# A change to a kernel

A Trainium2 kernel in Tile for eight cores. Each change is traced through the code before it is run; then its result is given, and at the end why.

## The inputs

From the reference program:

~~~python
kernel_name = 'mk_seq_preln_d1_jaxref_r8_8ba3ef'
~~~

The reference program's inputs, by name, type and shape, before any split over the cores:

~~~text
L0_attn_x: bfloat16 [4, 1024, 128]
L0_attn_Wq: bfloat16 [128, 128]
L0_attn_bq: bfloat16 [128]
L0_attn_Wk: bfloat16 [128, 128]
L0_attn_bk: bfloat16 [128]
L0_attn_Wv: bfloat16 [128, 128]
L0_attn_bv: bfloat16 [128]
L0_attn_Wo: bfloat16 [128, 128]
L0_attn_bo: bfloat16 [128]
L0_ffn_Wg: bfloat16 [128, 8]
L0_ffn_Ws1: bfloat16 [128, 256]
L0_ffn_Ws3: bfloat16 [128, 256]
L0_ffn_Ws2: bfloat16 [256, 128]
L0_ffn_We1: bfloat16 [8, 128, 256]
L0_ffn_We3: bfloat16 [8, 128, 256]
L0_ffn_We2: bfloat16 [8, 256, 128]
~~~

## The kernel

This version passes the check below.

~~~python
from contextlib import ExitStack
import ml_dtypes
import numpy as np
from concourse import bass, mybir
BF = mybir.dt.bfloat16
FH = mybir.dt.float16
F32 = mybir.dt.float32
ACT = mybir.ActivationFunctionType
ALU = mybir.AluOpType
ENG = mybir.EngineType
EPS = 1e-5
H, NS = 16, 4
SAFE = 39000.0
Y_LAG = 7
LEAD = 3
SCALE = 1.0 / float(np.sqrt(8.0))
def input_shard_spec():
    return {"L0_attn_x": (("core_a", "core_b"), None, None)}
def kernel(tc, ins, outs):
    nc = tc.nc
    out = outs[0]
    x = ins["L0_attn_x"]
    par = nc.gpsimd.partition_id() & 1
    par_pe = {}
    k = np.arange(128)[:, None]
    i = np.arange(64)[None, :]
    masks = np.stack([np.where(k <= 2 * i + p, 1.0, 0.0) for p in range(2)], 0).astype(ml_dtypes.bfloat16)
    mask_d = nc.inline_tensor(masks, name="causal_masks")
    c = np.arange(256)[None, :]
    keeps = np.stack([np.where(c <= 2 * k + p, 1.0, 0.0) for p in range(2)], 0).astype(ml_dtypes.bfloat16)
    keep_d = nc.inline_tensor(keeps, name="causal_keep")
    k_scr = nc.dram_tensor("k_scr", [128, 1024], FH)
    q_scr = nc.dram_tensor("q_scr", [128, NS * 128], FH)
    v_scr = nc.dram_tensor("v_scr", [H, 1024, 8], BF)
    hm = np.zeros((128, H, 128), np.float16)
    for h in range(H):
        hm[8 * h : 8 * h + 8, h, :] = 1.0
    hm_d = nc.inline_tensor(hm, name="head_masks")
    with ExitStack() as st:
        cp = st.enter_context(tc.sbuf_pool(name="const", bufs=1))
        wk = st.enter_context(tc.sbuf_pool(name="work", bufs=2))
        pp = st.enter_context(tc.sbuf_pool(name="probs", bufs=12))
        sm = st.enter_context(tc.sbuf_pool(name="small", bufs=4))
        psA = st.enter_context(tc.psum_pool(name="psA", bufs=1))
        ps_stack = st.enter_context(ExitStack())
        psS = ps_stack.enter_context(tc.psum_pool(name="psS", bufs=3))
        psF = []
        tl = st.enter_context(tc.sbuf_pool(name="tail", bufs=14))
        sl = st.enter_context(tc.sbuf_pool(name="slow", bufs=1))
        x4 = st.enter_context(tc.sbuf_pool(name="x2", bufs=1))
        x_sb = cp.tile([128, 8, 128], BF, name="x_sb")
        xv = x[0].rearrange("(s p) d -> p s d", p=128)
        identt = cp.tile([128, 128], BF, name="ident")
        idht = cp.tile([128, 128], FH, name="idh")
        ident, idh = identt[:], idht[:]
        wraw = cp.tile([128, 4, 128], BF, name="wraw")
        bqk = cp.tile([128, 2], BF, name="bqk")
        hmask = cp.tile([128, H, 128], FH, name="hmask")
        bvo = cp.tile([128, 2, 128], BF, name="bvo")
        cmask = cp.tile([128, 64], BF, name="cmask")
        xq = cp.tile([128, NS, 128], BF, name="xq")
        wg = cp.tile([128, 8], BF, name="wg")
        w1 = cp.tile([128, 9, 256], BF, name="w1")
        w3 = cp.tile([128, 9, 256], BF, name="w3")
        w2 = cp.tile([128, 9, 2, 128], BF, name="w2")
        def attn_in(nm):
            return ins["L0_attn_" + nm]
        def ffn_in(nm):
            return ins["L0_ffn_" + nm]
        nc.sync.dma_start(out=x_sb[:, 0:2, :], in_=xv[:, 0:2, :])
        nc.scalar.dma_start(out=wraw[:, 0, :], in_=attn_in("Wq")[:, :])
        nc.sync.dma_start(out=wraw[:, 1, :], in_=attn_in("Wk")[:, :])
        nc.sync.dma_start(out=bqk[:, 0:1], in_=attn_in("bq")[:, None])
        nc.sync.dma_start(out=bqk[:, 1:2], in_=attn_in("bk")[:, None])
        nc.sync.dma_start(out=x_sb[:, 2:4, :], in_=xv[:, 2:4, :])
        nc.sync.dma_start(out=hmask[:, 0:8, :], in_=hm_d[:, 0:8, :])
        nc.sync.dma_start(out=hmask[:, 8:16, :], in_=hm_d[:, 8:16, :])
        nc.sync.dma_start(out=wraw[:, 2, :], in_=attn_in("Wv")[:, :])
        nc.sync.dma_start(out=bvo[:, 0, :], in_=attn_in("bv")[None, :].to_broadcast([128, 128]))
        nc.sync.dma_start(out=x_sb[:, 4:8, :], in_=xv[:, 4:8, :])
        nc.sync.dma_start(out=wraw[:, 3, :], in_=attn_in("Wo")[:, :])
        nc.sync.dma_start(out=bvo[:, 1, :], in_=attn_in("bo")[None, :].to_broadcast([128, 128]))
        nc.sync.dma_start(out=wg[:], in_=ffn_in("Wg")[:, :])
        nc.sync.dma_start(out=w1[:, 8, :], in_=ffn_in("Ws1")[:, :])
        nc.sync.dma_start(out=w3[:, 8, :], in_=ffn_in("Ws3")[:, :])
        nc.sync.dma_start(out=w2[:, 8], in_=ffn_in("Ws2").rearrange("(c f) d -> f c d", f=128))
        nc.sync.dma_start(out=w1[:, 0:8, :], in_=ffn_in("We1").rearrange("e d f -> d e f"))
        nc.sync.dma_start(out=w3[:, 0:8, :], in_=ffn_in("We3").rearrange("e d f -> d e f"))
        for c in range(2):
            nc.sync.dma_start(out=w2[:, 0:8, c, :], in_=ffn_in("We2").rearrange("e (c f) d -> c f e d", f=128)[c])
        nhalf = cp.tile([128, 8], F32, name="nhalf")
        inv_e = cp.tile([128, 8], F32, name="inv_e")
        qall = cp.tile([128, NS, 128], FH, name="qall")
        ones = cp.tile([128, 128], FH, name="ones")
        same_head = cp.tile([128, 128], FH, name="same_head")
        aslow = cp.tile([128, NS, H, 8], FH, name="aslow")
        flag = cp.tile([128, 1], mybir.dt.int32, name="flag")
        aall = cp.tile([128, NS, H, 8], FH, name="aall")
        vaug = cp.tile([128, 8, H, 9], BF, name="vaug")
        bqkf = cp.tile([128, 2], F32, name="bqkf")
        wT = cp.tile([128, 3, 128], BF, name="wT")
        woT = cp.tile([128, 128], FH, name="woT")
        epst = cp.tile([128, 1], F32, name="epst")
        xn = cp.tile([128, 8, 128], FH, name="xn")
        xT = cp.tile([128, 8, 128], FH, name="xT")
        kT = cp.tile([128, 8, 128], FH, name="kT")
        qm = [cp.tile([128, H, 128], FH, name=f"qm{j}") for j in range(NS)]
        mv = cp.tile([128, 8, 2], F32, name="mv")
        rstd = cp.tile([128, 8], F32, name="rstd")
        xb = cp.tile([128, NS, 128], F32, name="xb")
        osb = [cp.tile([128, 128], BF, name=f"osb{j}") for j in range(NS)]
        every = [cp.tile([128, 8, 128], BF, name=f"every{j}") for j in range(NS)]
        xTq = xT[:].rearrange("p s t -> p (s t)").rearrange("p (j i t) -> p j i t", j=NS, t=2)
        sched = ExitStack()
        sched.enter_context(tc.manual_schedule(engines={ENG.PE, ENG.Activation, ENG.DVE, ENG.Pool}))
        def bn(src, mvt):
            stt = sm.tile([128, 6], F32, name="bnst")
            nc.vector.bn_stats(stt[:], src)
            nc.vector.bn_aggr(mvt, stt[:])
        sts = {}
        def p_stats1(j):
            sts[j] = sm.tile([128, 2, 6], F32, name="bnst2")
            for n in range(2):
                nc.vector.bn_stats(sts[j][:, n, :], x_sb[:, 2 * j + n, :])
        def p_stats2(j):
            for n in range(2):
                nc.vector.bn_aggr(mv[:, 2 * j + n, :], sts[j][:, n, :])
        def p_stats(j):
            p_stats1(j)
            p_stats2(j)
        def p_rstd_pool(j):
            sl = slice(2 * j, 2 * j + 2)
            ve = sm.tile([128, 2], F32, name="ve")
            nc.vector.tensor_scalar_add(ve[:], mv[:, sl, 1], EPS)
            nc.gpsimd.tensor_tensor(rstd[:, sl], ve[:], nhalf[:, 0:2], ALU.pow)
        def p_xn(j, eng):
            for s in (2 * j, 2 * j + 1):
                eng.tensor_scalar(xn[:, s, :], x_sb[:, s, :], mv[:, s, 0:1], rstd[:, s : s + 1], ALU.subtract, ALU.mult)
        def p_slot():
            return psA.tile([128, 512], F32, tag="misc", name="pro")
        def p_xT_mm(j, slot=None):
            pt = (p_slot() if slot is None else slot)[:, 0:128].bitcast(FH).rearrange("p (s t) -> p s t", s=2)
            for s in (2 * j, 2 * j + 1):
                nc.tensor.transpose(pt[:, s - 2 * j, :], xn[:, s, :], idh)
            return pt
        def p_xT_cp(j, pt):
            nc.vector.tensor_copy(xT[:, 2 * j : 2 * j + 2, :], pt)
        def p_qk_mm(j, slot=None):
            pk = (p_slot() if slot is None else slot)
            nc.tensor.matmul(pk[:, 0:128], wT[:, 0, :], xTq[:, j, :, bass.ds(par_pe[0], 1)], start=True, stop=True)
            nc.tensor.matmul(pk[:, 256:512], wT[:, 1, :], xT[:, 2 * j : 2 * j + 2, :], start=True, stop=True)
            return pk
        def p_qk_cp(j, pk):
            nc.vector.tensor_scalar_add(qall[:, j, :], pk[:, 0:128], bqkf[:, 0:1])
        def p_kT(j, pk, eng):
            kp = pk[:, 256:512].rearrange("p (s t) -> p s t", s=2)
            kt = kT[:, 2 * j : 2 * j + 2, :]
            if eng is nc.scalar:
                nc.scalar.activation(kt, kp, ACT.Identity, bias=bqkf[:, 1:2])
            else:
                eng.tensor_scalar_add(kt, kp, bqkf[:, 1:2])
        def p_qm(j, eng, h0, n):
            eng.tensor_tensor(qm[j][:, h0 : h0 + n, :], qall[:, j, :].unsqueeze(1).to_broadcast([128, n, 128]), hmask[:, h0 : h0 + n, :], ALU.mult)
        def p_v_mm(j, slot=None):
            pv_ = (p_slot() if slot is None else slot)[:, 256:512].rearrange("p (s t) -> p s t", s=2)
            for s in (2 * j, 2 * j + 1):
                nc.tensor.matmul(pv_[:, s - 2 * j, :], xT[:, s, :], wT[:, 2, :], start=True, stop=True)
            return pv_
        def p_v_cp(j, pv_):
            for s in (2 * j, 2 * j + 1):
                nc.vector.tensor_tensor(
                    vaug[:, s, :, 0:8],
                    pv_[:, s - 2 * j, :].rearrange("p (h d) -> p h d", h=H),
                    bvo[:, 0, :].rearrange("p (h d) -> p h d", h=H),
                    ALU.add,
                )
        def p_wT_mm(n, slot=None):
            pw = (p_slot() if slot is None else slot)[:, 128:192].bitcast(BF)
            nc.tensor.transpose(pw, wraw[:, n, :], ident)
            return pw
        def p_wT_cp(n, pw):
            nc.vector.tensor_copy(woT[:] if n == 3 else wT[:, n, :], pw)
        units = []
        for j in range(NS):
            order = [2 * j, 2 * j + 1] + list(range(2 * j))
            for kb in order:
                if kb == 2 * j + 1:
                    units.append((j, kb, list(range(16)), 64))
                else:
                    units.append((j, kb, list(range(8)), 0))
                    units.append((j, kb, list(range(8, 16)), 0))
        n_u = len(units)
        s_tiles, p_tiles, pv_t = {}, {}, {}
        last_of = {j: max(u for u in range(n_u) if units[u][0] == j) for j in range(NS)}
        pv_left = {j: sum(len(un[2]) for un in units if un[0] == j) for j in range(NS)}
        pv_first = {j: True for j in range(NS)}
        def e_qk(u):
            j, kb, heads, c0 = units[u]
            n = len(heads)
            s = psS.tile([128, 1024], F32, tag="S", name="S")
            s_tiles[u] = s
            for g in range(2):
                hs = heads[g * n // 2 : (g + 1) * n // 2]
                nc.tensor.matmul(
                    s[:, 512 * g : 512 * (g + 1)], kT[:, kb, :], qm[j][:, hs[0] : hs[-1] + 1, c0:128], start=True, stop=True
                )
        def e_exp(u):
            j, kb, heads, c0 = units[u]
            n, w = len(heads), 128 - c0
            p = pp.tile([128, n, w], BF, tag="P", name="P")
            p_tiles[u] = p
            nc.scalar.activation(p[:], s_tiles.pop(u)[:].rearrange("p (h q) -> p h q", h=n), ACT.Exp, scale=SCALE)
            if kb >= 2 * j:
                for g in range(0, n, 8):
                    ph = p[:, g : g + 8, 0:64]
                    nc.gpsimd.tensor_tensor(ph, ph, cmask[:].unsqueeze(1).to_broadcast([128, 8, 64]), ALU.mult)
        def e_pv(u):
            j, kb, heads, c0 = units[u]
            if j not in pv_t:
                pv_t[j] = psA.tile([128, H, 9], F32, tag="pv", name="pv")
            p = p_tiles.pop(u)
            for a, h in enumerate(heads):
                pv_left[j] -= 1
                nc.tensor.matmul(
                    pv_t[j][c0:128, h, :], p[:, a, :], vaug[:, kb, h, :], start=pv_first[j], stop=pv_left[j] == 0, skip_group_check=True
                )
                pv_first[j] = False
        x1s, x2Ts, ys = {}, {}, {}
        def normalise(j):
            pv = pv_t[j]
            rl = sm.tile([128, H], F32, name="rl")
            return [
                lambda: nc.vector.reciprocal(rl[:], pv[:, :, 8]),
                lambda: nc.vector.tensor_tensor(aall[:, j], pv[:, :, 0:8], rl[:].unsqueeze(2).to_broadcast([128, H, 8]), ALU.mult),
            ]
        gates, wlast, scaled_Ts = {}, [], []
        def e_gate(key):
            gates[key][0] -= 1
            if gates[key][0]:
                return
            _, pg, ex = gates.pop(key)
            nc.scalar.activation(ex[:], pg[:, :, 0:2], ACT.Exp, scale=-1.0)
        def g_slot_post(js, tag, last):
            n, j0 = len(js), js[0]
            def bank(shape, dt, name):
                return psA.tile(shape, dt, tag=tag, name=name)
            def small(shape, name):
                return sm.tile(shape, F32, name=name + str(n))
            yield [lambda: patch(j0, n)]
            pt = bank([128, n, 128], FH, "pat")
            for i in range(n):
                nc.tensor.transpose(pt[:, i, :], aall[:, j0 + i].rearrange("p h d -> p (h d)"), idh)
            yield None
            aT = wk.tile([128, n, 128], FH, name=f"aT{n}")
            yield [lambda: nc.vector.tensor_copy(aT[:], pt[:])]
            po = bank([128, n, 128], F32, "po")
            for i in range(n):
                nc.tensor.matmul(po[:, i, :], aT[:, i, :], woT[:], start=True, stop=True)
            yield None
            x1 = x4.tile([128, n, 128], F32, name=f"x1_{n}")
            mv2 = small([128, n, 2], "mv2")
            stt = small([128, n, 6], "bnst")
            ve = small([128, n], "ve2")
            for i in range(n):
                x1s[j0 + i] = x1[:, i, :]
            yield (
                [lambda: nc.vector.tensor_tensor(x1[:], po[:], xb[:, j0 : j0 + n, :], ALU.add)]
                + [lambda i=i: nc.vector.bn_stats(stt[:, i, :], x1[:, i, :]) for i in range(n)]
                + [lambda i=i: nc.vector.bn_aggr(mv2[:, i, :], stt[:, i, :]) for i in range(n)]
                + [lambda: nc.vector.tensor_scalar_add(ve[:], mv2[:, :, 1], EPS)]
            )
            r2 = small([128, n], "r2")
            nc.gpsimd.tensor_tensor(r2[:], ve[:], nhalf[:, 0:n], ALU.pow)
            yield None
            if not last:
                yield []
                yield None
            if not last:
                yield []
                yield None
            xn2 = wk.tile([128, n, 128], FH, name=f"xn2_{n}")
            yield [
                lambda i=i: nc.vector.tensor_scalar(
                    xn2[:, i, :], x1[:, i, :], mv2[:, i, 0:1], r2[:, i : i + 1], ALU.subtract, ALU.mult
                )
                for i in range(n)
            ]
            pt2 = bank([128, n, 128], FH, "pt2")
            for i in range(n):
                nc.tensor.transpose(pt2[:, i, :], xn2[:, i, :], idh)
            yield None
            x2T = x4.tile([128, n, 9, 128], FH, name=f"x2T{n}")
            for i in range(n):
                x2Ts[j0 + i] = x2T[:, i]
            yield [lambda: nc.vector.tensor_copy(x2T[:, :, 8, :], pt2[:])]
            pg = bank([128, n, 8], F32, "pg")
            for i in range(n):
                nc.tensor.matmul(pg[:, i, :], x2T[:, i, 8, :], wg[:], start=True, stop=True)
            yield None
            ex = small([128, n, 2], "ex")
            m8 = small([128, n, 8], "m8")
            mt = small([128, n, 8], "mt")
            rest = small([128, n, 8], "rest")
            keep = small([128, n, 8], "keep")
            k0 = small([128, n, 8], "k0")
            k1 = small([128, n, 8], "k1")
            den = small([128, n], "den")
            rden = small([128, n], "rden")
            wgt = sm.tile([128, n, 8], F32 if last else FH, name=f"wgt{n}")
            lg = small([128, n, 8], "lg")
            def wide(t, c):
                return t[:, :, c : c + 1].to_broadcast([128, n, 8])
            first = [lambda: nc.vector.tensor_copy(lg[:], pg[:])]
            first += [lambda i=i: nc.vector.max(m8[:, i, :], lg[:, i, :]) for i in range(n)]
            if last:
                first.append(lambda: nc.gpsimd.tensor_tensor(ex[:, 0], inv_e[:, 0:2], m8[:, 0, 0:2], ALU.pow))
            else:
                gates[tag] = [2, m8, ex]
            first += [lambda: nc.vector.memset(mt[:, :, 2:8], 3.0e38), lambda: nc.vector.tensor_copy(mt[:, :, 0:2], m8[:, :, 0:2])]
            first += [lambda i=i: nc.vector.match_replace(rest[:, i, :], mt[:, i, :], lg[:, i, :], -3.0e38) for i in range(n)]
            first += [
                lambda: nc.vector.tensor_tensor(keep[:], lg[:], rest[:], ALU.is_gt),
                lambda: nc.vector.tensor_tensor(k0[:], lg[:], wide(m8, 0), ALU.is_equal),
                lambda: nc.vector.tensor_tensor(k0[:], k0[:], keep[:], ALU.mult),
                lambda: nc.vector.tensor_tensor(k1[:], keep[:], k0[:], ALU.subtract),
            ]
            if last:
                for i in range(0, len(first), 2):
                    yield first[i : i + 2]
                    yield None
            else:
                yield first
                yield None
            if not last:
                yield []
                yield None
            ops = [
                lambda: nc.vector.tensor_scalar(ex[:], ex[:], 1.0e37, 1.0, ALU.min, ALU.add),
                lambda: nc.vector.tensor_tensor(den[:], ex[:, :, 0], ex[:, :, 1], ALU.add),
                *([lambda: nc.vector.tensor_scalar_mul(den[:], den[:], 3.0)] if last else []),
                lambda: nc.vector.tensor_tensor(k0[:], k0[:], wide(ex, 1), ALU.mult),
                lambda: nc.vector.tensor_tensor(k1[:], k1[:], wide(ex, 0), ALU.mult),
                lambda: nc.vector.reciprocal(rden[:], den[:]),
                lambda: nc.vector.tensor_tensor(k0[:], k0[:], k1[:], ALU.add),
                lambda: nc.vector.tensor_tensor(wgt[:], k0[:], rden[:].unsqueeze(2).to_broadcast([128, n, 8]), ALU.mult),
            ]
            if last:
                wlast.append(wgt)
                for i in range(0, len(ops), 2):
                    yield ops[i : i + 2]
                    yield None
                return
            xs = [x4.tile([128, 8, 128], FH, name=f"xs{i}") for i in range(n)]
            def scaled(i, c, eng):
                es = slice(4 * c, 4 * c + 4)
                eng.tensor_tensor(
                    xs[i][:, es, :],
                    xn2[:, i, :].unsqueeze(1).to_broadcast([128, 4, 128]),
                    wgt[:, i, es].unsqueeze(2).to_broadcast([128, 4, 128]),
                    ALU.mult,
                )
            def half(i, c, pt3):
                nc.vector.tensor_copy(x2T[:, i, 4 * c : 4 * c + 4, :], pt3[:, 4 * c : 4 * c + 4, :])
            def scaled_T(i):
                if i < 2:
                    pt3 = bank([128, 8, 128], FH, "pt3")
                else:
                    pt3 = psF[0].tile([128, 8, 128], FH, tag="J", bufs=5, name="pt3")
                for e in range(8):
                    nc.tensor.transpose(pt3[:, e, :], xs[i][:, e, :], idh)
                return [lambda c=c: half(i, c, pt3) for c in range(2)]
            yield ops
            yield None
            yield [lambda c=c: scaled(0, c, nc.vector) for c in range(2)] + [
                lambda i=i, c=c: scaled(i, c, nc.gpsimd) for i in range(1, n) for c in range(2)
            ]
            scaled_Ts.extend(lambda i=i: scaled_T(i) for i in range(n))
            yield None
        def mm_h(o, j, e):
            for f in range(2):
                nc.tensor.matmul(o[:, f, :], w1[:, e, 128 * f : 128 * f + 128], x2Ts[j][:, 8, :], start=True, stop=True)
        def mm_g(o, j, e):
            for f in range(2):
                nc.tensor.matmul(o[:, f, :], w3[:, e, 128 * f : 128 * f + 128], x2Ts[j][:, 8 if j == NS - 1 else e, :], start=True, stop=True)
        jobs = [(j, 8) for j in range(NS - 2)] + [(j, e) for j in range(NS - 2) for e in range(8)]
        order = [8] + list(range(8))
        mix = [NS - 1] * LEAD + [NS - 2, NS - 1] * (9 - LEAD) + [NS - 2] * LEAD
        left = {NS - 2: list(order), NS - 1: list(order)}
        jobs += [(j, left[j].pop(0)) for j in mix]
        j_tiles, j_silu, j_prod = {}, {}, {}
        def f_hg(k):
            s = psF[0].tile([128, 2, 2, 128], F32, tag="J", bufs=5, name="hg")
            j_tiles[k] = s
            mm_h(s[:, 0], *jobs[k])
            mm_g(s[:, 1], *jobs[k])
        def f_silu(k):
            a = tl.tile([128, 2, 128], BF, tag="tsilu", name="tsilu")
            j_silu[k] = a
            nc.scalar.activation(a[:], j_tiles[k][:, 0], ACT.Silu)
        def f_prod(k):
            b = tl.tile([128, 2, 128], BF, tag="tprod", name="tprod")
            j_prod[k] = b
            if k in on_pool:
                gs = tl.tile([128, 2, 128], BF, tag="tgate", name="tgate")
                nc.scalar.copy(gs[:], j_tiles.pop(k)[:, 1])
                nc.gpsimd.tensor_tensor(b[:], gs[:], j_silu.pop(k)[:], ALU.mult)
            else:
                nc.vector.tensor_tensor(b[:], j_tiles.pop(k)[:, 1], j_silu.pop(k)[:], ALU.mult)
        def y_at(j, e):
            if j < NS - 1 or e == 8:
                if "all" not in y_t:
                    y_t["all"] = psA.tile([128, NS, 128], F32, tag="misc", name="yall")
                return "all", y_t["all"][:, j, :]
            c = e % 2
            if c not in y_t:
                if c:
                    y_t[c] = psF[0].tile([128, 4, 128], F32, tag="Y", bufs=1, name="ylast1")
                else:
                    y_t[c] = psA.tile([128, 4, 128], F32, tag="pv", name="ylast0")
            return e, y_t[c][:, e // 2, :]
        def f_y(k):
            j, e = jobs[k]
            b = j_prod.pop(k)
            key, dst = y_at(j, e)
            first = final = True
            if key == "all":
                y_left[0] -= 1
                first, final = key not in y_open, not y_left[0]
                y_open.add(key)
            for f in range(2):
                nc.tensor.matmul(dst, b[:, f, :], w2[:, e, f, :], start=first and f == 0, stop=final and f == 1, skip_group_check=True)
        acc = {}
        def f_out(k):
            j, e = jobs[k]
            if j == NS - 1:
                src = y_at(j, e)[1]
                sc = 1.0 / 3.0 if e == 8 else wlast[0][:, 0, e : e + 1]
                lane = e % 2
                dst = tl.tile([128, 128], F32, tag="acc", name="acc")
                if e == 1:
                    nc.vector.tensor_scalar(dst[:], src, sc, None, ALU.mult)
                else:
                    prev = x1s[j] if e == 8 else acc[lane][:]
                    nc.vector.scalar_tensor_tensor(dst[:], src, sc, prev, ALU.mult, ALU.add)
                acc[lane] = dst
                if e == 7:
                    nc.vector.tensor_tensor(osb[j][:], acc[0][:], acc[1][:], ALU.add)
                    send(j)
            elif e == 7:
                nc.vector.scalar_tensor_tensor(osb[j][:], y_t["all"][:, j, :], 1.0 / 3.0, x1s[j], ALU.mult, ALU.add)
                send(j)
        y_t, y_open = {}, set()
        y_left = [sum(j < NS - 1 or e == 8 for j, e in jobs)]
        on_pool = {k for k in range(len(jobs) - 4) if k % 2}
        def stage(name, queue):
            r = pe_phase(name, queue)
            if state[name] == "dve" and queue:
                r = pe_phase(name, queue)
            return r
        def phase2():
            while posts:
                for op in stage("posts", posts):
                    op()
                for key in list(gates):
                    e_gate(key)
            for dl, v in sorted(pend_pv):
                if v == n_u - 1:
                    ps_stack.close()
                    psF.append(st.enter_context(tc.psum_pool(name="psF", bufs=1, reuse_waits="tile")))
                    ops = scaled_Ts[0]()
                    f_hg(0)
                    for op in ops:
                        op()
                e_pv(v)
            tail = [g_slot_post([NS - 1], "pv", True)]
            state["tail"] = "dve"
            n_j = len(jobs)
            for op in normalise(NS - 1):
                op()
            done_y = done_out = 0
            k = 0
            while done_out < n_j:
                outs_ready = done_y
                for _ in range(2):
                    if done_y < n_j and (done_y <= k - Y_LAG or k >= n_j):
                        f_y(done_y)
                        done_y += 1
                if 1 <= k < n_j:
                    f_hg(k)
                chain, chain3 = [], []
                if k % 2 == 0:
                    chain3 = stage("tail", tail)
                if k in (2, 12):
                    chain = scaled_Ts[1 if k == 2 else 2]()
                if k < n_j:
                    f_silu(k)
                while done_out < outs_ready:
                    f_out(done_out)
                    done_out += 1
                for op in chain3:
                    op()
                if k < n_j:
                    f_prod(k)
                for op in chain:
                    op()
                k += 1
        ov = out.rearrange("b (j p t) d -> j p b t d", j=NS, t=2)
        def send(j):
            inc = cc.remote_dma_broadcast_einops(every[j][:], osb[j][:], remote_sem=cc.sems[j], repeat="R p f -> S p R f")
            cc.wait_inc(cc.sems[j], inc, acquire=[every[j][:]])
            nc.sync.dma_start(out=ov[j], in_=every[j][:].rearrange("p (b t) d -> p b t d", t=2))
        cc = st.enter_context(tc.collective(replica_groups=[list(range(8))], shared_outs=[e[:] for e in every], sems=NS))
        warm = cp.tile([128, 512], FH, name="warm")
        par_pe[0] = nc.tensor.partition_id() & 1
        nc.vector.memset(warm[:], 0.0)
        nc.vector.memset(epst[:], EPS)
        nc.gpsimd.memset(ident, 1.0)
        nc.gpsimd.affine_select(ident, ident, pattern=[[-1, 128]], compare_op=ALU.is_equal, fill=0.0, base=0, channel_multiplier=1)
        nc.gpsimd.tensor_copy(idh, ident)
        nc.gpsimd.memset(nhalf[:], -0.5)
        nc.gpsimd.memset(inv_e[:], float(np.exp(-1.0)))
        nc.gpsimd.dma_start(out=cmask[:], in_=mask_d[bass.ds(par, 1), :, :].rearrange("o k i -> (o k) i"))
        nc.gpsimd.tensor_copy(bqkf[:], bqk[:])
        wps = psA.tile([128, 512], F32, tag="pv", name="wps")
        def warm_up(n, w=512):
            for _ in range(n):
                nc.tensor.matmul(wps[:, 0:w], warm[:, 0:128], warm[:, 0:w], start=True, stop=True)
        warm_up(4)
        p_stats(0)
        sd = sm.tile([128, 2], F32, name="sd")
        nc.scalar.activation(sd[:], mv[:, 0:2, 1], ACT.Sqrt, bias=epst[:])
        nc.vector.reciprocal(rstd[:, 0:2], sd[:])
        pw = psS.tile([128, 2, 128], BF, tag="S", name="pwqk")
        for n in range(2):
            nc.tensor.transpose(pw[:, n, :], wraw[:, n, :], ident)
        warm_up(7, 128)
        nc.scalar.copy(wT[:, 0:2, :], pw[:])
        nc.scalar.preload_act_table(ACT.Exp)
        p_xn(0, nc.vector)
        p_stats1(1)
        pt = p_xT_mm(0)
        warm_up(4, 128)
        p_xT_cp(0, pt)
        p_stats2(1)
        p_rstd_pool(1)
        nc.gpsimd.memset(vaug[:, :, :, 8:9], 1.0)
        nc.gpsimd.memset(ones[:], 1.0)
        nc.gpsimd.tensor_copy(same_head[:].rearrange("p (h d) -> p h d", d=8), hmask[:, :, 0:8])
        nc.gpsimd.dma_start(
            out=xq[:], in_=x[0].rearrange("(j p t) d -> p j t d", p=128, t=2)[:, :, bass.ds(par, 1), :].rearrange("p j t d -> p j (t d)")
        )
        pk = p_qk_mm(0)
        warm_up(4)
        p_qk_cp(0, pk)
        p_kT(0, pk, nc.scalar)
        p_qm(0, nc.vector, 0, 4)
        p_qm(0, nc.vector, 4, 4)
        e_qk(0)
        p_xn(1, nc.vector)
        pt = p_xT_mm(1)
        p_qm(0, nc.vector, 8, 8)
        e_qk(1)
        p_xT_cp(1, pt)
        pk1 = p_qk_mm(1)
        p_stats(2)
        p_rstd_pool(2)
        p_qk_cp(1, pk1)
        p_qm(1, nc.vector, 0, 4)
        p_qm(1, nc.vector, 4, 4)
        def slow_attention():
            gp, ve = nc.gpsimd, nc.vector
            bad = nc.values_load(flag[0:1, 0:1], engines=[ENG.Pool, ENG.DVE, ENG.SP], min_val=0, max_val=1)
            with tc.If(bad > 0):
                keep = sl.tile([128, 256], BF, name="skeep")
                gp.dma_start(out=keep[:], in_=keep_d[bass.ds(par, 1), :, :].rearrange("o k i -> (o k) i"))
                neg = sl.tile([128, 256], F32, name="sneg")
                ve.tensor_scalar(neg[:], keep[:], 9.0e15, -9.0e15, ALU.mult, ALU.add)
                nc.sync.dma_start(out=k_scr[:, :], in_=kT[:].rearrange("p s t -> p (s t)"))
                nc.sync.dma_start(out=q_scr[:, :], in_=qall[:].rearrange("p j i -> p (j i)"))
                for s in range(8):
                    nc.sync.dma_start(out=v_scr[:, 128 * s : 128 * s + 128, :].rearrange("h k d -> k h d"), in_=vaug[:, s, :, 0:8])
                for j in range(NS):
                    n = 256 * (j + 1)
                    qt = sl.tile([128, 128], FH, name="sqt")
                    nc.sync.dma_start(out=qt[:], in_=q_scr[:, 128 * j : 128 * j + 128].rearrange("d i -> i d"))
                    for h0 in range(0, H, 4):
                        sc = sl.tile([128, 4, 1024], F32, name="ssc")
                        m = sl.tile([128, 4], F32, name="sm")
                        l = sl.tile([128, 4], F32, name="sl")
                        oc = sl.tile([128, NS, 32], F32, name="soc")
                        o = sl.tile([128, 32], F32, name="so")
                        for c in range(j + 1):
                            ks = slice(256 * c, 256 * c + 256)
                            big = sl.tile([128, 32, 256], F32, name="sbig")
                            for d0 in (0, 16):
                                kb = sl.tile([128, 16, 256], FH, tag="skv", name="skb")
                                r0 = 8 * h0 + d0
                                nc.sync.dma_start(out=kb[:], in_=k_scr[r0 : r0 + 16, ks].unsqueeze(0).to_broadcast([128, 16, 256]))
                                qh = qt[:, r0 : r0 + 16].unsqueeze(2).to_broadcast([128, 16, 256])
                                gp.tensor_tensor(big[:, d0 : d0 + 16, :], kb[:], qh, ALU.mult)
                            ve.tensor_reduce(
                                sc[:, :, ks], big[:].rearrange("p (h d) k -> p h k d", d=8), mybir.AxisListType.X, ALU.add
                            )
                        gp.tensor_scalar_mul(sc[:, :, 0:n], sc[:, :, 0:n], SCALE)
                        dg = sc[:, :, n - 256 : n]
                        gp.tensor_tensor(dg, dg, keep[:].unsqueeze(1).to_broadcast([128, 4, 256]), ALU.mult)
                        gp.tensor_tensor(dg, dg, neg[:].unsqueeze(1).to_broadcast([128, 4, 256]), ALU.add)
                        ve.tensor_reduce(m[:], sc[:, :, 0:n], mybir.AxisListType.X, ALU.max)
                        mb = m[:].unsqueeze(2).to_broadcast([128, 4, n])
                        gp.tensor_tensor(sc[:, :, 0:n], mb, sc[:, :, 0:n], ALU.subtract)
                        gp.tensor_tensor(sc[:, :, 0:n], inv_e[:, 0:1].unsqueeze(2).to_broadcast([128, 4, n]), sc[:, :, 0:n], ALU.pow)
                        ve.tensor_reduce(l[:], sc[:, :, 0:n], mybir.AxisListType.X, ALU.add)
                        ve.reciprocal(l[:], l[:])
                        for c in range(j + 1):
                            ks = slice(256 * c, 256 * c + 256)
                            big = sl.tile([128, 32, 256], F32, name="sbig")
                            for i in range(4):
                                vb = sl.tile([128, 256, 8], BF, tag="skv", name="svb")
                                nc.sync.dma_start(out=vb[:], in_=v_scr[h0 + i, ks, :].unsqueeze(0).to_broadcast([128, 256, 8]))
                                gp.tensor_tensor(
                                    big[:, 8 * i : 8 * i + 8, :],
                                    vb[:].rearrange("p k d -> p d k"),
                                    sc[:, i, ks].unsqueeze(1).to_broadcast([128, 8, 256]),
                                    ALU.mult,
                                )
                            ve.tensor_reduce(oc[:, c, :], big[:], mybir.AxisListType.X, ALU.add)
                        ve.tensor_reduce(o[:], oc[:, 0 : j + 1, :].rearrange("p c x -> p x c"), mybir.AxisListType.X, ALU.add)
                        ve.tensor_tensor(
                            aslow[:, j, h0 : h0 + 4, :],
                            o[:].rearrange("p (h d) -> p h d", d=8),
                            l[:].unsqueeze(2).to_broadcast([128, 4, 8]),
                            ALU.mult,
                        )
        def patch(j0, n):
            nc.vector.copy_predicated(
                aall[:, j0 : j0 + n].rearrange("p j h d -> p (j h d)"),
                flag[:].to_broadcast([128, 128 * n]),
                aslow[:, j0 : j0 + n].rearrange("p j h d -> p (j h d)"),
            )
        def g_prologue():
            yield []
            yield None
            yield [lambda: p_qm(1, nc.vector, 8, 8), lambda: p_xn(2, nc.vector)]
            slot = p_slot()
            pt2 = p_xT_mm(2, slot)
            pw = p_wT_mm(2, slot)
            yield None
            yield [lambda: p_xT_cp(2, pt2), lambda: p_wT_cp(2, pw), lambda: p_stats1(3)]
            pk2 = p_qk_mm(2)
            yield None
            yield [lambda: p_qk_cp(2, pk2), lambda: p_kT(2, pk2, nc.vector), lambda: p_stats2(3), lambda: p_rstd_pool(3)]
            pvp0 = p_v_mm(0)
            yield None
            yield [lambda: p_v_cp(0, pvp0), lambda: p_qm(2, nc.vector, 0, 4)]
            pvp1 = p_v_mm(1)
            yield None
            yield [lambda: p_v_cp(1, pvp1), lambda: p_qm(2, nc.vector, 4, 4)]
            pw = p_wT_mm(3)
            yield None
            yield [lambda: p_wT_cp(3, pw), lambda: p_qm(2, nc.vector, 8, 8)]
            pvp2 = p_v_mm(2)
            yield None
            yield [lambda: p_v_cp(2, pvp2), lambda: p_xn(3, nc.vector)]
            yield None
            yield []
            pt3 = p_xT_mm(3)
            yield None
            yield [lambda: p_xT_cp(3, pt3)]
            pk3 = p_qk_mm(3)
            yield None
            yield [lambda: p_qk_cp(3, pk3), lambda: p_kT(3, pk3, nc.vector)]
            pvp3 = p_v_mm(3)
            yield None
            sqk = cp.tile([128, 8, 128], FH, name="sqk")
            sqq = cp.tile([128, NS, 128], FH, name="sqq")
            nmx = cp.tile([128, 3], F32, name="nmx")
            okt = cp.tile([128, 1], FH, name="okt")
            def square(dst, src):
                return lambda: nc.vector.tensor_tensor(dst, src, src, ALU.mult)
            def norms(rhs):
                nm = p_slot()
                nc.tensor.matmul(nm[:], same_head[:], rhs, start=True, stop=True)
                return nm
            def peak(i, nm):
                return lambda: nc.vector.tensor_reduce(nmx[:, i : i + 1], nm[:], mybir.AxisListType.X, ALU.max)
            yield [lambda: p_v_cp(3, pvp3), lambda: p_qm(3, nc.vector, 0, 4)]
            yield None
            yield [lambda: p_qm(3, nc.vector, 4, 4)]
            yield None
            nc.gpsimd.tensor_tensor(xb[:], xq[:], bvo[:, 1, :].unsqueeze(1).to_broadcast([128, NS, 128]), ALU.add)
            nc.gpsimd.memset(aslow[:], 0.0)
            yield [lambda: p_qm(3, nc.vector, 8, 8)]
            yield None
            yield [square(sqk[:, 0:4, :], kT[:, 0:4, :]), square(sqk[:, 4:8, :], kT[:, 4:8, :])]
            nm = norms(sqk[:, 0:4, :])
            yield None
            yield [peak(0, nm), square(sqq[:], qall[:])]
            yield None
            yield []
            nm = norms(sqk[:, 4:8, :])
            yield None
            yield [peak(1, nm)]
            yield None
            yield []
            nm = norms(sqq[:])
            yield None
            yield [
                peak(2, nm),
                lambda: nc.vector.tensor_tensor(nmx[:, 0:1], nmx[:, 0:1], nmx[:, 1:2], ALU.max),
                lambda: nc.vector.tensor_tensor(nmx[:, 0:1], nmx[:, 0:1], nmx[:, 2:3], ALU.mult),
                lambda: nc.vector.tensor_scalar(okt[:], nmx[:, 0:1], SAFE, None, ALU.is_le),
            ]
            yield None
            yield []
            cnt = p_slot()
            nc.tensor.matmul(cnt[:, 0:1], ones[:], okt[:], start=True, stop=True)
            yield None
            yield [lambda: nc.vector.tensor_scalar(flag[:], cnt[:, 0:1], 127.5, None, ALU.is_lt)]
            yield None
        def resume(queue):
            while queue:
                r = next(queue[0], "end")
                if r != "end":
                    return r
                queue.pop(0)
            return None
        def weave(streams):
            streams = [list(x) for x in streams if x]
            while streams:
                for x in streams:
                    x.pop(0)()
                streams = [x for x in streams if x]
        pros, posts = [g_prologue()], []
        pend_pv, fin = [], []
        state = {"pros": "dve", "posts": "dve"}
        def pe_phase(name, queue):
            if state[name] == "pe" and queue:
                resume(queue)
                state[name] = "dve"
                return []
            if queue:
                r = resume(queue)
                if queue:
                    state[name] = "pe"
                return r or []
            return []
        for u in range(n_u):
            e_exp(u)
            if u == 1:
                p_kT(1, pk1, nc.scalar)
            if u == max(v for v in range(n_u) if units[v][1] == 2 * NS - 1) + 1:
                slow_attention()
            for key in list(gates):
                e_gate(key)
            if u + 2 < n_u:
                e_qk(u + 2)
            streams = [normalise(j) for j in fin]
            if NS - 2 in fin:
                posts.append(g_slot_post(list(range(NS - 1)), "misc", False))
            fin = []
            post_ops = pe_phase("posts", posts)
            if state["posts"] == "dve" and posts:
                post_ops = pe_phase("posts", posts)
            pro_ops = pe_phase("pros", pros)
            if state["pros"] == "dve" and pros:
                pro_ops = pe_phase("pros", pros)
            weave([[f for x in streams for f in x]])
            weave([pro_ops])
            weave([post_ops])
            c0 = units[u][3]
            diag = units[u][1] >= 2 * units[u][0]
            pend_pv.append((u + (5 if u < 3 else 6 + (c0 > 0) if diag else 3 if u < n_u - 6 else 2), u))
            for dl, v in sorted(pend_pv):
                if dl <= u:
                    e_pv(v)
                    pend_pv.remove((dl, v))
                    if pv_left[units[v][0]] == 0 and units[v][0] < NS - 1:
                        fin.append(units[v][0])
        nc.scalar.preload_act_table_set("silu_and_others")
        phase2()
        sched.close()
~~~

## The check

Each version is built for the chip and then run in the instruction-level simulator with its race detector on. The run must end, and the outputs must be finite and agree with the reference within bounds. A version can fail by a data race, a semaphore race, a deadlock, NaN or inf, wrong values, a read of memory that it has not written, or a refusal by the build. The simulator fills memory that was never written with NaN and refuses most reads of bytes that still belong to an earlier tile. Tile gives a tile its slot at its first write; tiles of one tag take their slots in the order in which the code first writes them, while other ready work may be reordered; a deadlock over slots is found when the kernel is built.

## Change 1, to the kernel above

~~~diff
--- before.py
+++ after.py
@@ -13,6 +13,8 @@
 SAFE = 39000.0
 Y_LAG = 7
 LEAD = 3
+WARM = 2
+P_LAG = 1
 SCALE = 1.0 / float(np.sqrt(8.0))
 def input_shard_spec():
     return {"L0_attn_x": (("core_a", "core_b"), None, None)}
@@ -362,7 +364,7 @@
             def half(i, c, pt3):
                 nc.vector.tensor_copy(x2T[:, i, 4 * c : 4 * c + 4, :], pt3[:, 4 * c : 4 * c + 4, :])
             def scaled_T(i):
-                if i < 2:
+                if i < 1:
                     pt3 = bank([128, 8, 128], FH, "pt3")
                 else:
                     pt3 = psF[0].tile([128, 8, 128], FH, tag="J", bufs=5, name="pt3")
@@ -371,8 +373,16 @@
                 return [lambda c=c: half(i, c, pt3) for c in range(2)]
             yield ops
             yield None
-            yield [lambda c=c: scaled(0, c, nc.vector) for c in range(2)] + [
-                lambda i=i, c=c: scaled(i, c, nc.gpsimd) for i in range(1, n) for c in range(2)
+            yield [
+                lambda i=i, c=c, g=g: scaled(i, c, g)
+                for i, c, g in [
+                    (0, 0, nc.vector),
+                    (0, 1, nc.gpsimd),
+                    (1, 0, nc.vector),
+                    (1, 1, nc.gpsimd),
+                    (2, 0, nc.gpsimd),
+                    (2, 1, nc.gpsimd),
+                ]
             ]
             scaled_Ts.extend(lambda i=i: scaled_T(i) for i in range(n))
             yield None
@@ -382,10 +392,10 @@
         def mm_g(o, j, e):
             for f in range(2):
                 nc.tensor.matmul(o[:, f, :], w3[:, e, 128 * f : 128 * f + 128], x2Ts[j][:, 8 if j == NS - 1 else e, :], start=True, stop=True)
-        jobs = [(j, 8) for j in range(NS - 2)] + [(j, e) for j in range(NS - 2) for e in range(8)]
+        jobs = [(j, 8) for j in range(NS - 1)] + [(j, e) for j in range(NS - 2) for e in range(8)]
         order = [8] + list(range(8))
-        mix = [NS - 1] * LEAD + [NS - 2, NS - 1] * (9 - LEAD) + [NS - 2] * LEAD
-        left = {NS - 2: list(order), NS - 1: list(order)}
+        mix = [NS - 1] * LEAD + [NS - 2, NS - 1] * (9 - LEAD) + [NS - 2] * (LEAD - 1)
+        left = {NS - 2: list(range(8)), NS - 1: list(order)}
         jobs += [(j, left[j].pop(0)) for j in mix]
         j_tiles, j_silu, j_prod = {}, {}, {}
         def f_hg(k):
@@ -451,7 +461,7 @@
                 send(j)
         y_t, y_open = {}, set()
         y_left = [sum(j < NS - 1 or e == 8 for j, e in jobs)]
-        on_pool = {k for k in range(len(jobs) - 4) if k % 2}
+        on_pool = {k for k in range(len(jobs) - 4) if k % 2 and k >= 7}
         def stage(name, queue):
             r = pe_phase(name, queue)
             if state[name] == "dve" and queue:
@@ -465,13 +475,18 @@
                     e_gate(key)
             for dl, v in sorted(pend_pv):
                 if v == n_u - 1:
+                    dummy = psS.tile([128, 1024], F32, tag="S", name="dummy")
+                    for _ in range(WARM):
+                        nc.tensor.matmul(dummy[:, 0:512], warm[:, 0:128], warm[:], start=True, stop=True)
                     ps_stack.close()
                     psF.append(st.enter_context(tc.psum_pool(name="psF", bufs=1, reuse_waits="tile")))
-                    ops = scaled_Ts[0]()
                     f_hg(0)
-                    for op in ops:
-                        op()
+                    f_hg(1)
+                    f_hg(2)
                 e_pv(v)
+            ops = scaled_Ts[0]()
+            for op in ops:
+                op()
             tail = [g_slot_post([NS - 1], "pv", True)]
             state["tail"] = "dve"
             n_j = len(jobs)
@@ -482,16 +497,16 @@
             while done_out < n_j:
                 outs_ready = done_y
                 for _ in range(2):
-                    if done_y < n_j and (done_y <= k - Y_LAG or k >= n_j):
+                    if done_y < n_j and (done_y <= k - Y_LAG or k >= n_j + P_LAG):
                         f_y(done_y)
                         done_y += 1
-                if 1 <= k < n_j:
+                if 3 <= k < n_j:
                     f_hg(k)
                 chain, chain3 = [], []
                 if k % 2 == 0:
                     chain3 = stage("tail", tail)
-                if k in (2, 12):
-                    chain = scaled_Ts[1 if k == 2 else 2]()
+                if k in (0, 8):
+                    chain = scaled_Ts[1 if k == 0 else 2]()
                 if k < n_j:
                     f_silu(k)
                 while done_out < outs_ready:
@@ -499,10 +514,10 @@
                     done_out += 1
                 for op in chain3:
                     op()
-                if k < n_j:
-                    f_prod(k)
                 for op in chain:
                     op()
+                if 0 <= k - P_LAG < n_j:
+                    f_prod(k - P_LAG)
                 k += 1
         ov = out.rearrange("b (j p t) d -> j p b t d", j=NS, t=2)
         def send(j):
~~~

### Trace

1. The hunks in order.
 - `WARM = 2` and `P_LAG = 1` are new constants.
 - `scaled_T`: only i = 0 takes the "misc" bank of psA. i = 1 joins i = 2 in psF tag "J".
 - Scaling: six halves of xs0..xs2 are dealt to Vector and GpSimd in a new order.
 - `jobs`: (2,8) moves from the mix to index 2.
 - `on_pool` loses k = 1, 3, 5.
 - phase2: a `dummy` tile in tag "S", two warm matmuls, and f_hg(0..2) before the last e_pv. `scaled_Ts[0]()` comes after it.
 - Loop: f_hg from k = 3, transposes at k = 0 and 8, products one trip later, and the y drain starts at n_j + 1.

2. Do the job lists match? The prefix has 3 + 16 = 19 entries. The mix has 3 + 12 + 2 = 17 entries, so n_j is still 36. Block 2 appears 6 + 2 = 8 times against `list(range(8))`. Block 3 appears 3 + 6 = 9 times against nine in `order`. Neither pop meets an empty list, and nothing is left over. Indices: 3..10 are (0,0..7), 11..18 are (1,0..7), 19 is (3,8), 20 is (3,0), 21 is (3,1), 22 is (2,0), 33 is (3,7), and 34 and 35 are (2,6) and (2,7).

3. Scaling: is each half written exactly once? The pairs (0,0),(0,1),(1,0),(1,1),(2,0),(2,1) cover all three tiles, and n is 3 because the post takes `list(range(NS - 1))`. The GpSimd operands are xs, xn2 and wgt, all SBUF tiles, so the PSUM ban is not touched. The defaults `g=g` bind each engine. Two engines write disjoint halves of one xs tile, and the later transposes read both; Tile adds those waits.

4. The dummy. It is [128,1024] fp32, two banks, in tag "S" with three slots. Its slot last held unit n_u-3, whose exp was issued in the main loop, so the slot's release does not depend on anything later. The matmul writes `dummy[:, 0:512]`, one bank, with start and stop both set. The operands are `warm`, memset at the start over all 512 columns. `warm` is bound in kernel before phase2 is called. No one reads dummy, so its unwritten half is harmless. Its only accessor is TensorE, and the J tile that later covers its bank is also written first by TensorE, whose matmuls complete in program order.

5. Early f_hg(0), f_hg(1), f_hg(2). The jobs are (0,8), (1,8), (2,8). Both mm_h and mm_g read `x2Ts[j][:, 8, :]`. Who writes that for j = 2? `x2T[:, :, 8, :]` is copied for all three blocks in the post, and `while posts:` has drained before this line. Nothing here reads experts 0..7. The three tiles overlay old S banks whose readers are exps already issued. Those exps do not depend on the last e_pv, so TensorE cannot block itself. Is n_u-1 really last in `sorted(pend_pv)`? Its deadline is u+2, above those of the other pending units, so yes.

6. PSUM total: J is 5 banks, Y is 1, psA has misc and pv. That is 8 banks, and before the close S has 6 plus 2. An hg tile is 512 fp32 = 2 KiB and pt3 is 1024 × 2 B = 2 KiB, one bank each.

7. The slot order in tag J is the deadlock question. First writes run hg0, hg1, hg2, pt3(1) at k=0, hg3 at k=3, hg4, hg5, hg6, hg7, hg8, pt3(2) at k=8, hg9 and so on.
 - k=4: hg4 needs pt3(1), copied out at k=0.
 - k=5 and 6: hg5 needs hg0 (product at k=1), and hg6 needs hg1 (product at k=2).
 - k=7: hg7 needs hg2 (product at k=3).
 - k=8: hg8 needs hg3 (product at k=4), and pt3(2) needs hg4 (product at k=5).
 - k=9: hg9 needs hg5 (k=6).
 - k=13: by hg13, pt3(2) has freed its slot, copied at k=8.
 - k=35: hg35 needs hg30, product at k=31.
 
 Each release is issued before the write that waits for it, so the delayed product leaves room.

8. Are x2T experts ready? f_hg(3) reads x2T block 0, expert 0. `ops = scaled_Ts[0]()` and its two halves precede the loop. f_hg(11) needs block 1, whose copies are issued at k=0. The first (2,e) with e < 8 is f_hg(22), after the copies at k=8. Block 3 reads only slot 8; see step 10.

9. The misc bank: pt3(0) is written after the post's pg, whose reader `lg` copy is issued. Its halves are read before k=0. yall comes with the first f_y at k=7. No other misc tile lies between, now that block 1 uses J.

10. Tail stages run at even k, one group per call. Groups are patch k=0, aT 2, x1 4, xn2 6, x2T 8, then five of `first` at 10..18. There are eight ops in four groups at 20..26, so wgt is written at k=26. f_hg(19) reads x2T of block 3 at k=19, after k=8. The first `wlast` use is f_out(20): f_y(20) runs at k=27 and f_out at k=28. That order holds by two trips. The pv bank: normalise(3) is issued before the tail's first transpose at k=2, and ylast0 comes only at k=27, after the pg read at k=10.

11. Product lag against f_y. f_prod(k-1) is last in trip k, and f_y(m) runs at k = m+7 while its product was at m+1. At k=36 f_y(29) runs and f_prod(35) is issued; the drain opens at `k >= n_j + P_LAG` = 37 with 30 and 31, and reaches 34 and 35 at k=39. No pop of `j_prod` misses. f_out(34) and f_out(35) fall at k=40, and the loop ends. About six products are alive against 14 buffers, and tsilu lives one trip. In each odd `on_pool` trip, `nc.scalar.copy` follows silu(k+1) on ScalarE; silu(k+1) waits only on f_hg(k+1), already issued, so there is no circle.

12. The accumulation in yall. The Trainium skill's PSUM page says a first_mm clears the bits of the whole bank, and later matmuls overwrite where the bit is clear. The start is only on f_y(0); (1,8), (2,8) and (3,8) find clear bits in their own columns and overwrite. y_left counts 9·3 + 1 = 28, and reaches zero at job 35 = (2,7), the last "all" job. f_out(10) and f_out(18) read blocks 0 and 1 after all nine of their jobs. Block 2 is read at f_out(35) after all nine. Tile keeps the reads and TensorE writes of that bank apart.

13. Block 3's lanes: 8 then 0 on lane 0, and e = 1 opens lane 1. Then 2..7 ascend, so the sums are those wanted. The sends go 0, 1, 3, 2, each on its own semaphore.

14. SBUF gains no new tile; the tags and sizes stay the same.

15. Weighing: every moved producer still precedes its reader, the slots free in order, and the operands are legal. The riskiest new access is pt3(1) sharing J with three early hg tiles; `if 3 <= k < n_j` together with f_prod(0) at k=1 closes it. The remaining doubt is how the pool switch treats the never-read dummy, which the printed lines make look harmless. The forecast is a pass.

Verdict before the run: it passes the check (chance of passing: 90 in 100).

### Result

The version passed the check.

## Why change 1 passed

A near version deadlocked:

~~~text
concourse.bass_interp.DeadlockException: Deadlock detected!
Core 0, ins I-2137, BassTilePoolBoundary (release boundary of pool psS) from kernel.py::484 deadlocked waiting for instruction I-2196, InstTensorTensor from kernel.py::424 to complete in instruction I-2137
Core 0, ins I-2137, BassTilePoolBoundary (release boundary of pool psS) from kernel.py::484 deadlocked waiting for instruction I-2188, InstTensorTensor from kernel.py::424 to complete in instruction I-2137
Core 0, ins I-2137, BassTilePoolBoundary (release boundary of pool psS) from kernel.py::484 deadlocked waiting for instruction I-3287, BassTileRelease from test.py::544 to start in instruction I-2137
[cut]
~~~

From that version to this one:

~~~diff
--- before.py
+++ after.py
@@ -399,10 +399,4 @@
         jobs += [(j, left[j].pop(0)) for j in mix]
         j_tiles, j_silu, j_prod = {}, {}, {}
-        def f_hg2():
-            s = psS.tile([128, 2, 2, 2, 128], F32, tag="S", name="hgw")
-            for k in range(2):
-                j_tiles[k] = s[:, k]
-                mm_h(s[:, k, 0], *jobs[k])
-                mm_g(s[:, k, 1], *jobs[k])
         def f_hg(k):
             s = psF[0].tile([128, 2, 2, 128], F32, tag="J", bufs=5, name="hg")
@@ -482,14 +476,16 @@
             for dl, v in sorted(pend_pv):
                 if v == n_u - 1:
+                    dummy = psS.tile([128, 1024], F32, tag="S", name="dummy")
+                    for _ in range(WARM):
+                        nc.tensor.matmul(dummy[:, 0:512], warm[:, 0:128], warm[:], start=True, stop=True)
                     ps_stack.close()
                     psF.append(st.enter_context(tc.psum_pool(name="psF", bufs=1, reuse_waits="tile")))
-                    dummy = psF[0].tile([128, 512], F32, tag="J", bufs=5, name="dummy")
-                    for _ in range(WARM):
-                        nc.tensor.matmul(dummy[:], warm[:, 0:128], warm[:], start=True, stop=True)
-                    ops = scaled_Ts[0]()
-                    for op in ops:
-                        op()
+                    f_hg(0)
+                    f_hg(1)
                     f_hg(2)
                 e_pv(v)
+            ops = scaled_Ts[0]()
+            for op in ops:
+                op()
             tail = [g_slot_post([NS - 1], "pv", True)]
             state["tail"] = "dve"
@@ -774,6 +770,4 @@
             if u + 2 < n_u:
                 e_qk(u + 2)
-            if u == n_u - 2:
-                f_hg2()
             streams = [normalise(j) for j in fin]
             if NS - 2 in fin:
~~~

The easiest place to break is the switch from psS to psF at `ps_stack.close()`. The message shows that the release boundary of psS waits for the accessors of its tiles. The code puts the four compute engines under `tc.manual_schedule`, so an accessor written after the close, behind work that needs a psF tile, likely cannot come ahead of the boundary.

The near version put jobs 0 and 1 into one psS tile, `hgw`, from `if u == n_u - 2: f_hg2()`. That tile is read by `f_silu` and `f_prod`, which run only in the loop of `phase2`, after the close. The message has I-2137, the psS boundary, waiting for I-2196 and I-2188, both InstTensorTensor from one source line. These are likely the products of jobs 0 and 1. It also waits for BassTileRelease I-3287 to start, likely the release of `hgw`. The message does not name the tile.

In the passing version, `f_hg(0)`, `f_hg(1)` and `f_hg(2)` stand after the close and take psF tag "J". What psS still holds is finished by instructions written earlier: every `e_exp` ran in the main loop. `dummy` has only its two matmuls, written before the close, and no reader. No psS release looks past the boundary.

On a chip. No chip run of this version is shown, and a pass in the simulator leaves that open.

The trace in hindsight. The forecast was right. Step 5 decided it ("exps already issued"), with step 4 for `dummy`.

Step 11, "In each odd `on_pool` trip": the odd jobs 7 to 31 have their products, and so the scalar copy, in even trips 8 to 32. Its "silu(k+1) waits only on f_hg(k+1)" omits the `tsilu` slot, which waits for a product 14 jobs back, issued earlier.

Step 15 says `if 3 <= k < n_j` "together with f_prod(0) at k=1 closes it" for pt3(1). That tile takes the fourth of five J slots, still unused; f_prod(0) frees the slot for hg5. It also ranks this above the psS boundary, the place where the near version failed.

The pass settles the open doubt on the never-read `dummy`, in the simulator.

To carry over. When work is moved ahead of a pool's close under a manual schedule, list every tile of the closing pool and check that its last reader is written before the close, not only its writer.
